# A change to a kernel

A Trainium2 kernel in raw Bass. Each change is traced through the code before it is run; then its result is given, and at the end why.

## The inputs

The reference program's inputs, by name, type and shape:

~~~text
x: float32 [32, 64, 1024]
cond_128: float32 [32, 128]
L0_cond_W0: float32 [128, 128]
L0_cond_b0: float32 [128]
L0_cond_W1: float32 [128, 128]
L0_cond_b1: float32 [128]
L0_cond_W2: float32 [128, 8]
L0_cond_b2: float32 [8]
L0_cond_weight: float32 [8, 64, 64, 1]
L0_cond_bias_k: float32 [8, 64]
L0_ffn_W_base: float32 [1024, 1024]
L0_ffn_gate_W: float32 [8, 1024]
L0_ffn_A: float32 [8, 8, 1024]
L0_ffn_B: float32 [8, 1024, 8]
~~~

## The kernel

This version passes the check below. Parts that the changes do not touch are left out, as marked.

~~~python
import concourse.bass as bass
from concourse import mybir
from contextlib import ExitStack
F32 = mybir.dt.float32
F32R = mybir.dt.float32r
U32 = mybir.dt.uint32
I32 = mybir.dt.int32
ACT = mybir.ActivationFunctionType
ALU = mybir.AluOpType
AX = mybir.AxisListType
P = 128
BATCH, CH, D = 32, 64, 1024
TOK = BATCH * CH
TILES = TOK // P
PAIRS = TILES // 2
KC = D // P
K = 8
E, R = 8, 8
ER = E * R
SCALING = 2.0
HID = 128
GZ = E + ER
OG = P // K // 2
NG = CH // OG
REP = P // K
AGG_BANK = 2
GS = 160
WB = 366
# ... lines 29 to 35 stand in the diff
NCOL = GZ + D
assert sum(WIDTH) == NCOL
SKIP = [GZ, 0, 0]
OUT0 = [0, WIDTH[0] - GZ, WIDTH[0] - GZ + WIDTH[1]]
OUTN = [WIDTH[0] - GZ, WIDTH[1], WIDTH[2]]
# ... lines 41 to 47 left out
PIECES = G * KC // PC
PER_G = KC // PC
WARM = 10
def build(nc, x, xt, wext, wn, bt, small, out):
    x_t = x.rearrange("b c h -> (b c) h").rearrange("(t p) h -> t p h", p=P)
    out_t = out.rearrange("b c h -> (b c) h").rearrange("(t p) h -> t p h", p=P)
    with ExitStack() as ctx:
        def sb(name, shape, dt=F32):
            return ctx.enter_context(nc.sbuf_tensor(name, shape, dt))
        def ps(name):
            return ctx.enter_context(nc.psum_tensor(name, [P, 512], F32))
        def sem(name):
            return ctx.enter_context(nc.semaphore(name))
        def over(name, shape, at, dt=F32):
            return nc.alloc_sbuf_tensor_at(name, shape, dt, offset=at)
# ... lines 63 to 67 left out
        u2 = over("u2", [P, WB], raw_at + 8192)
        u3 = over("u3", [P, WB], raw_at + 9664)
        lora2 = over("lora2", [P, 2, ER], raw_at + 11136)
        late_at = raw_at + 4 * KC * WIDTH[0]
        s_raw = [over(f"s_raw{n}", [P, D // 2], late_at + 2048 * n) for n in range(2)]
        c22 = over("c22", [P, WB], late_at + 4096)
        S_AT = {1: 5568, 2: 19328, 3: 9664, 4: 15232}
        s_hi = {n: over(f"s{n}_hi", [P, D // 2], late_at + at, F32R) for n, at in S_AT.items()}
        s_lo = {n: over(f"s{n}_lo", [P, D // 2], late_at + at + 2048, F32R) for n, at in S_AT.items()}
        zl_hi = over("zl_hi", [P, WB], late_at + S_AT[1], F32R)
        zl_lo = over("zl_lo", [P, WB], late_at + S_AT[1] + 1472, F32R)
        small_at = late_at + 13760
        zg = over("zg", [P, 2, GZ], small_at)
        top2 = over("top2", [P, 2, 8], small_at + 576)
        top2_at = over("top2_at", [P, 2, 8], small_at + 640, U32)
        onehot2 = over("onehot2", [P, 2, 2, E], small_at + 704)
        gate_w = over("gate_w", [P, 2, 2, E], small_at + 960)
        gate2 = over("gate2", [P, 2, E], small_at + 1216)
        ratio2 = over("ratio2", [P, 2, 1], small_at + 1280)
        denom2 = over("denom2", [P, 2, 1], small_at + 1312)
        weight2 = over("weight2", [P, 2, 2], small_at + 1344)
        w_hi = sb("w_hi", [P, KC * NCOL], F32R)
# ... lines 90 to 102 stand in the diff
        par = sb("par", [P, C_ALL])
        b_hi = over("b_hi", [P, D], par_at, F32R)
        b_lo = sb("b_lo", [P, D], F32R)
        xt_raw = sb("xt_raw", [P, 2, D])
        xt_hi = sb("xt_hi", [P, 2, D], F32R)
        xt_lo = sb("xt_lo", [P, 2, D], F32R)
        z_hi = sb("z_hi", [P, NCOL], F32R)
        z_lo = sb("z_lo", [P, NCOL], F32R)
        out_sb = sb("out_sb", [P, 2, D])
# ... lines 112 to 118 stand in the diff
        ones_32 = sb("ones_32", [P, P])
        att_max = sb("att_max", [BATCH, 1])
        att_exp = sb("att_exp", [BATCH, K])
        att_sum = sb("att_sum", [BATCH, 1])
# ... lines 123 to 125 left out
        att_diag = sb("att_diag", [P, OG, TILES])
        ident32 = sb("ident32", [BATCH, BATCH])
        group_mask = sb("group_mask", [P, REP])
        ident = sb("ident", [P, P])
# ... lines 130 to 141 left out
        gate = sb("gate", [P, E])
        lora = sb("lora", [P, ER])
        lora_split = sb("lora_split", [P, 2, ER], F32R)
# ... lines 145 to 152 stand in the diff
        s_ps = ps("s_ps")
        mlp_loaded = sem("mlp_loaded")
        par_loaded = sem("par_loaded")
# ... lines 156 to 162 left out
        consts = sem("consts")
        ones_ready = sem("ones_ready")
        ones32_ready = sem("ones32_ready")
# ... lines 166 to 175 left out
        bias_ready = sem("bias_ready")
        agg_mm = sem("agg_mm")
        agg_ready = sem("agg_ready")
        w0_hi_ready = sem("w0_hi_ready")
# ... lines 180 to 186 stand in the diff
        bias_t_hi_ready = sem("bias_t_hi_ready")
        bias_t_lo_ready = sem("bias_t_lo_ready")
        row_zeroed = sem("row_zeroed")
# ... lines 190 to 209 left out
        tt_mm = sem("tt_mm")
        tt_copied = sem("tt_copied")
        bb_hi = sem("bb_hi")
# ... lines 213 to 225 stand in the diff
        x_lo_ready = sem("x_lo_ready")
        x0_hi_ready = sem("x0_hi_ready")
        x1_hi_ready = sem("x1_hi_ready")
# ... lines 229 to 239 left out
        main_done = sem("main_done")
# ... lines 241 to 243 left out
        agg_banks = [o_ps[1], o_ps[2], t_ps, z_ps[2]]
# ... lines 245 to 249 left out
        T_RAW = {1: 4, 2: 10, 3: 8, 4: 6}
# ... lines 251 to 257 left out
        def x_half(half):
            return slice(half * D // 2, (half + 1) * D // 2)
# ... lines 260 to 269 left out
        def _(sp):
            def load_xt(t, parity):
                sp.dma_start(xt_raw[:, parity, :], xt[t]).then_inc(xt_loaded[parity], 16)
            def load_xn(t, parity):
                sp.dma_start(x_nat[:, parity, :], x_t[t]).then_inc(xn_loaded[parity], 16)
            def load_x01(t, half):
                cols = x_half(half)
                sp.dma_start(xt_raw[:, t, cols], xt[t][:, cols]).then_inc((x0_loaded, x1_loaded)[t][half], 16)
            def load_w(n):
                sp.dma_start(piece(w_raw, n), piece(wext, n)).then_inc(w_loaded[n], 16)
# ... lines 280 to 282 left out
            sp.dma_start(par[:, 0:C_MLP], small[:, 0:C_MLP]).then_inc(mlp_loaded, 16)
# ... lines 284 to 288 left out
            sp.dma_start(par[:, C_MLP:C_ALL], small[:, C_MLP:C_ALL]).then_inc(par_loaded, 16)
            for n in range(PER_G, PIECES):
                load_w(n)
            for half in range(2):
                sp.dma_start(out_sb[half * ER:(half + 1) * ER, 0, :], bt).then_inc(bt_loaded, 16)
            sp.wait_ge(x01_lo_ready, 3)
            load_xt(2, 0)
            sp.wait_ge(w_lo_ready, PER_G)
            sp.wait_ge(g_part_ready, 1)
            load_xn(0, 0)
            load_xn(1, 1)
            def load_wn(n):
                sp.dma_start(w_nat[:, n % NAT, :], wn[n * P:(n + 1) * P, :]).then_inc(wn_loaded[n % NAT], 16)
            for n in range(NAT):
                load_wn(n)
            sp.wait_ge(x01_lo_ready, 4)
            load_xt(3, 1)
            for n in range(NAT, KC):
                sp.wait_ge(r_step, n - NAT + 1)
                load_wn(n)
            def load_rows(t):
                for row, src in ((ROW_HI, bias_t_hi), (ROW_HI + 1, bias_t_lo), (ROW_LO, bias_t_hi)):
                    sp.dma_start(lora_b[row:row + 1, t % 2, :].bitcast(F32),
                                 src[t:t + 1, :].bitcast(F32)).then_inc(row_loaded[t % 2], 16)
            def step(j, parity, keep=False):
                t = 2 * j + parity
                sp.wait_ge(evacuated, G * t)
                if not keep:
# ... lines 317 to 324 stand in the diff
            sp.wait_ge(x_lo_ready, 2)
            load_xt(5, 1)
            for t in range(2):
                sp.wait_ge(late_biased, t + 1)
                sp.dma_start(out_t[t], out_sb[:, t, :]).then_inc(out_stored[t], 16)
            step(1, 1)
            step(2, 0)
            def store(t, lo, hi):
                sp.dma_start(out_t[t][:, lo:hi], out_sb[:, t % 2, lo:hi]).then_inc(out_stored[t % 2], 16)
            for j in range(J0, PAIRS):
                q, e, f = j - J0, 2 * j, 2 * j + 1
                if j < PAIRS - 1:
                    sp.wait_ge(s_added, NS * q + 4)
                    load_xt(e + 2, 0)
                    sp.wait_ge(xx_lo, 2 * q + 1)
                    load_xt(f + 2, 1)
                    for t, at in ((e, 3), (f, 6)):
                        sp.wait_ge(emptied, NO * q + at)
                        store(t, 0, D)
# ... lines 344 to 346 left out
            sp.wait_ge(emptied, done + 2)
            store(e, 0, OUT0[2])
            sp.wait_ge(emptied, done + 4)
            store(f, 0, OUT0[2])
            sp.wait_ge(emptied, done + 5)
            store(f, OUT0[2], D)
            sp.wait_ge(emptied, done + 6)
            store(e, OUT0[2], D)
            sp.wait_ge(out_stored[0], (PAIRS + 1) * 16)
            sp.wait_ge(out_stored[1], (PAIRS + 1) * 16)
        @block.gpsimd
        def _(pool):
            nc.gpsimd.memset(ones[:, :], 1.0).then_inc(consts, 1)
            nc.gpsimd.memset(ones_r[:, :].bitcast(F32), 1.0).then_inc(ones_ready, 1)
            nc.gpsimd.memset(ident32[:, :], 0.0).then_inc(consts, 1)
            nc.gpsimd.memset(group_mask[:, :], 1.0).then_inc(consts, 1)
            nc.gpsimd.memset(ident[:, :], 0.0).then_inc(consts, 1)
            nc.gpsimd.memset(ones_32[:, :], 1.0).then_inc(ones32_ready, 1)
            nc.gpsimd.memset(blk_hi[:, :, :].bitcast(U32), 0).then_inc(zeros_ready, 1)
            nc.gpsimd.memset(blk_lo[:, :, :].bitcast(U32), 0).then_inc(zeros_ready, 1)
            pool.wait_ge(consts, 4)
            nc.gpsimd.affine_select(out=ident32[:, :], in_=ident32[:, :], compare_op=ALU.not_equal, fill=1.0,
                                    base=0, pattern=[[-1, BATCH]], channel_multiplier=1).then_inc(consts, 1)
            nc.gpsimd.affine_select(out=group_mask[:, :], in_=group_mask[:, :], compare_op=ALU.is_ge, fill=0.0,
                                    base=0, pattern=[[-K, REP]], channel_multiplier=1).then_inc(consts, 1)
            pool.wait_ge(consts, 6)
            nc.gpsimd.affine_select(out=group_mask[:, :], in_=group_mask[:, :], compare_op=ALU.is_ge, fill=0.0,
                                    base=K - 1, pattern=[[K, REP]], channel_multiplier=-1).then_inc(consts, 1)
            nc.gpsimd.affine_select(out=ident[:, :], in_=ident[:, :], compare_op=ALU.not_equal, fill=1.0,
                                    base=0, pattern=[[-1, P]], channel_multiplier=1).then_inc(consts, 1)
# ... lines 377 to 392 stand in the diff
                cols = x_half(half)
                act.wait_ge(x1_loaded[half], 16)
                nc.scalar.activation(xt_hi[:, 1, cols], xt_raw[:, 1, cols],
                                     ACT.Copy).then_inc((x1_hi_ready, x_hi_ready)[half], 1)
            def x_high(j, parity, first=False):
                t = 2 * j + parity
                act.wait_ge(xt_loaded[parity], j * 16)
                act.wait_ge(z_done, z_place(0, G - 1) if first else G * (t - 1))
                nc.scalar.activation(xt_hi[:, parity, :], xt_raw[:, parity, :], ACT.Copy).then_inc(x_hi_ready, 1)
            def w_high(n):
                act.wait_ge(w_loaded[n], 16)
                nc.scalar.activation(piece(w_hi, n), piece(w_raw, n), ACT.Copy).then_inc(w_hi_ready, 1)
            def z_high(t, g, first=False):
                act.wait_ge(z_done, z_place(t, g))
                if not first:
                    act.wait_ge(o_done, G * (t - 1) + g + 1)
                nc.scalar.activation(z_cols(z_hi, g), z_at(t, g)[:, 0:WIDTH[g]], ACT.Copy).then_inc(z_hi_ready, 1)
            def block_high(t, parity, first=False):
                if not first:
                    act.wait_ge(o_done, G * (t - 1))
                for s in range(2):
                    rows = slice(CH * s, CH * (s + 1))
                    nc.scalar.activation(blk_hi[rows, parity, rows],
                                         agg[rows, bass.ds(t, 1), :].rearrange("p t c -> p (t c)"),
                                         ACT.Copy).then_inc(blk_hi_ready, 1)
# ... lines 418 to 434 stand in the diff
                nc.scalar.activation(lora_b[0:ER, t % 2, :], t_ps[0:ER, 0:P], ACT.Copy).then_inc(lora_t_ready, 1)
            def t_high(n, h):
                dst, src = (t_hi[n][:, h * 2 * WB:(h + 1) * 2 * WB], T_RAW[n]) if n != 3 else (piece(w_hi, 8 + h), 8)
                nc.scalar.activation(dst, piece(w_raw, src + h), ACT.Copy).then_inc(t_hi_ready, 1)
            def step(j, parity, sums=False):
                t = 2 * j + parity
                z_high(t - 1, 2)
                lora_copy(t - 1)
# ... lines 443 to 450 stand in the diff
                    t_high(2, 0)
                    t_high(2, 1)
                z_high(t, 1)
                ratio_exp(t)
                if sums:
                    act.wait_ge(t_add, 2)
                    t_high(1, 0)
# ... lines 458 to 464 stand in the diff
                act.wait_ge(gate_step, GATE_STEPS * t + 3)
                nc.scalar.activation(ratio[:, 0:1], top[:, 0:1], ACT.Exp, bias=top[:, 1:2],
                                     scale=-1.0).then_inc(ratio_ready, 1)
            def gelu(layer, at):
                act.wait_ge(mlp_mm, layer + 1)
                nc.scalar.activation(act_g[:, layer, :], s_ps[:, BATCH * layer:BATCH * (layer + 1)], ACT.Gelu,
                                     bias=par[:, at:at + 1]).then_inc(mlp_g, 1)
# ... lines 472 to 480 left out
            nc.scalar.activation(att_exp[:, :], s_ps[0:BATCH, 64:64 + K], ACT.Exp, bias=att_max[:, 0:1],
                                 accum_out=att_sum[:, 0:1]).then_inc(att_exped, 1)
# ... lines 483 to 485 left out
            w_high(2 * PER_G)
            for g in range(NG // AGG_BANK):
                act.wait_ge(agg_mm, g + 1)
# ... lines 489 to 504 stand in the diff
            act.wait_ge(bt_loaded, 32)
            nc.scalar.activation(b_hi[:, :], out_sb[:, 0, :], ACT.Copy).then_inc(b_hi_ready, 1)
            z_high(0, 2, first=True)
            x_high(1, 0, first=True)
            z_high(1, 0)
            row_sum(0)
            lora_copy(0)
            block_high(1, 1, first=True)
            row_sum(1)
            z_high(1, 1)
            row_sum(2)
            row_sum(3)
            ratio_exp(1)
# ... lines 518 to 525 stand in the diff
            def ss_high(q, n):
                act.wait_ge(s_added, NS * q + n)
                nc.scalar.activation(s_hi[n][:, :], s_raw[n % 2 if n != 4 else 1][:, :], ACT.Copy).then_inc(s_hi_ready, 1)
            def xx_high(j, parity):
                act.wait_ge(xt_loaded[parity], j * 16)
                nc.scalar.activation(xt_hi[:, parity, :], xt_raw[:, parity, :], ACT.Copy).then_inc(xx_hi, 1)
            def bb_high(t, parity):
                for s in range(2):
                    rows = slice(CH * s, CH * (s + 1))
                    nc.scalar.activation(blk_hi[rows, parity, rows],
                                         agg[rows, bass.ds(t, 1), :].rearrange("p t c -> p (t c)"),
                                         ACT.Copy).then_inc(bb_hi, 1)
            def tt_copy(q, i):
                act.wait_ge(tt_mm, 2 * q + 2)
                cols = slice(P * i, P * (i + 1))
                nc.scalar.activation(lora_t[:, i, :], bank_z[:, cols], ACT.Copy).then_inc(tt_copied, 1)
                nc.scalar.activation(lora_b[0:ER, i, :], bank_z[0:ER, cols], ACT.Copy).then_inc(tt_copied, 1)
            def pair(j, first=False, last=False):
                q = j - J0
                if first:
                    z_high(2 * J0 - 1, 2)
                    lora_copy(2 * J0 - 1)
                    act.wait_ge(z_done, G * 2 * J0)
# ... lines 549 to 558 left out
                if first:
                    act.wait_ge(o_done, G * (2 * J0 - 1) + 1)
                zz_high(q, 1, bank_z[:, 0:WIDTH[0]], 0)
                if first:
                    act.wait_ge(o_done, G * (2 * J0 - 1))
# ... lines 564 to 569 left out
                if first:
                    act.wait_ge(t_lo_ready, 6)
                    ss_high(q, 1)
                    act.wait_ge(o_done, G * 2 * J0)
# ... lines 574 to 582 left out
                nc.scalar.activation(u2[:, :], bank_a[:, 0:WB], ACT.Copy).then_inc(p1_copied, 1)
# ... lines 584 to 594 left out
                if last:
                    act.wait_ge(u_done, NU * q + 3)
                    act.wait_ge(p_done, NP * q + 3)
                    nc.scalar.activation(zl_hi[:, :], c22[:, :], ACT.Copy).then_inc(last_hi, 1)
# ... lines 599 to 615 left out
        def _(dve):
            def x_low(t, half):
                cols = x_half(half)
                nc.vector.tensor_tensor(xt_lo[:, t, cols], xt_raw[:, t, cols],
                                        xt_hi[:, t, cols].bitcast(F32), ALU.subtract).then_inc(x01_lo_ready, 1)
            def w_low(n):
                dve.wait_ge(w0_hi_ready if n < 2 else w_hi_ready, n + 1 if n < 2 else n - 1)
                nc.vector.tensor_tensor(piece(w_lo, n), piece(w_raw, n), piece(w_hi, n).bitcast(F32),
                                        ALU.subtract).then_inc(w_lo_ready, 1)
            def z_low(t, g):
                dve.wait_ge(z_hi_ready, G * t + g + 1)
                nc.vector.tensor_tensor(z_cols(z_lo, g), z_at(t, g)[:, 0:WIDTH[g]], z_cols(z_hi, g).bitcast(F32),
                                        ALU.subtract).then_inc(z_lo_ready, 1)
            def block_low(t, parity):
                dve.wait_ge(blk_hi_ready, 2 * t + 2)
                for s in range(2):
                    rows = slice(CH * s, CH * (s + 1))
                    nc.vector.tensor_tensor(blk_lo[rows, parity, rows],
                                            agg[rows, bass.ds(t, 1), :].rearrange("p t c -> p (t c)"),
                                            blk_hi[rows, parity, rows].bitcast(F32),
                                            ALU.subtract).then_inc(blk_lo_ready, 1)
            def x_low_next(t, parity):
# ... lines 638 to 650 stand in the diff
                nc.vector.scalar_tensor_tensor(logits[:, :], w_gate[:, 0:E], bias[:, bass.ds(t, 1)],
                                               o_ps[0][:, 0:E], ALU.mult, ALU.add).then_inc(gate_step, 1)
                dve.wait_ge(gate_step, base + 1)
                nc.vector.scalar_tensor_tensor(z_a[:, :], w_gate[:, E:GZ], bias[:, bass.ds(t, 1)],
                                               o_ps[0][:, E:GZ], ALU.mult, ALU.add).then_inc(gate_step, 1)
                nc.vector.max(top[:, :], logits[:, :]).then_inc(gate_step, 1)
                dve.wait_ge(ratio_ready, t + 1)
                nc.vector.tensor_scalar(denom[:, :], ratio[:, :], 1.0, 1.0 / SCALING,
                                        ALU.add, ALU.mult).then_inc(gate_step, 1)
# ... lines 660 to 667 left out
                nc.vector.tensor_tensor(weight[:, 1:2], weight[:, 0:1], ratio[:, :],
                                        ALU.mult).then_inc(gate_step, 1)
                dve.wait_ge(gate_step, base + 7)
                nc.vector.tensor_scalar(gate_a[:, :], onehot[:, 0, :], weight[:, 0:1], None,
                                        ALU.mult).then_inc(gate_step, 1)
                dve.wait_ge(gate_step, base + 9)
                nc.vector.scalar_tensor_tensor(gate[:, :], onehot[:, 1, :], weight[:, 1:2], gate_a[:, :],
                                               ALU.mult, ALU.add).then_inc(gate_step, 1)
                dve.wait_ge(gate_step, base + 10)
                nc.vector.tensor_tensor(lora[:, :].rearrange("p (e r) -> p e r", r=R),
                                        z_a[:, :].rearrange("p (e r) -> p e r", r=R),
                                        gate[:, :, None].to_broadcast([P, E, R]),
                                        ALU.mult).then_inc(gate_step, 1)
# ... lines 681 to 683 left out
                nc.vector.tensor_tensor(lora_split[:, 1, :], lora[:, :], lora_split[:, 0, :].bitcast(F32),
                                        ALU.subtract).then_inc(gate_step, 1)
            def add_out(j, parity, first=False, groups=range(G)):
# ... lines 687 to 690 left out
                for g in groups:
                    cols = slice(OUT0[g], OUT0[g] + OUTN[g])
                    dve.wait_ge(main_done, G * t + g + 1)
                    nc.vector.tensor_tensor(out_sb[:, parity, cols], o_ps[g][:, SKIP[g]:SKIP[g] + OUTN[g]],
                                            x_nat[:, parity, cols], ALU.add).then_inc(evacuated, 1)
            def late_bias(t):
                nc.vector.scalar_tensor_tensor(out_sb[:, t, :], w_sum[:, :], bias[:, t:t + 1], out_sb[:, t, :],
                                               ALU.mult, ALU.add).then_inc(late_biased, 1)
            def t_sum(n, h):
                a, b = {1: (8, 4), 3: (10, 8), 2: (10, 4), 4: (6, 10)}[n]
                nc.vector.tensor_tensor(piece(w_raw, T_RAW[n] + h), piece(w_raw, a + h), piece(w_raw, b + h),
                                        ALU.subtract).then_inc(t_add, 1)
            def t_low(n, h):
                dve.wait_ge(t_hi_ready, {1: 0, 2: 2, 4: 4, 3: 6}[n] + h + 1)
                hi, lo = (t_hi[n], t_lo[n]) if n != 3 else (w_hi, w_lo)
                at = slice(h * 2 * WB, (h + 1) * 2 * WB) if n != 3 else slice(KC * FIRST[2] + h * 2 * WB,
                                                                            KC * FIRST[2] + (h + 1) * 2 * WB)
                nc.vector.tensor_tensor(lo[:, at], piece(w_raw, T_RAW[n] + h), hi[:, at].bitcast(F32),
                                        ALU.subtract).then_inc(t_lo_ready, 1)
            def step(j, parity, early=False, late=False, last=False):
# ... lines 711 to 718 stand in the diff
                x_low_next(t + 1, 1 - parity)
# ... lines 720 to 729 stand in the diff
                    t_low(1, 1)
                z_low(t, 1)
                gating(t)
                if early:
# ... lines 734 to 742 left out
            def x0_high(half):
                cols = x_half(half)
                dve.wait_ge(x0_loaded[half], 16)
                nc.vector.tensor_copy(xt_hi[:, 0, cols], xt_raw[:, 0, cols]).then_inc(x0_hi_ready, 1)
# ... lines 747 to 769 left out
            nc.vector.tensor_scalar(att_rep[:, :, :], att_exp[:, None, :].to_broadcast([BATCH, REP, K]),
                                    att_inv[:, 0:1], None, ALU.mult).then_inc(att_step, 1)
            w_low(3)
            dve.wait_ge(att_mm, 1)
            nc.vector.tensor_copy(att_t[:, :], s_ps[:, 96:96 + BATCH]).then_inc(att_step, 1)
            dve.wait_ge(att_step, 4)
            dve.wait_ge(consts, 7)
            for s in range(2):
                rows = slice(CH * s, CH * (s + 1))
                att_s = att_t[rows, :].rearrange("p (t s) -> p t s", s=2)[:, :, s]
                nc.vector.tensor_tensor(att_diag[rows, :, :],
                                        group_mask[rows, OG * s:OG * (s + 1), None].to_broadcast([CH, OG, TILES]),
                                        att_s[:, None, :].to_broadcast([CH, OG, TILES]),
                                        ALU.mult).then_inc(diag_ready, 1)
            nc.vector.tensor_reduce(g_part[:, :],
                                    w_raw[:, 0:KC * WIDTH[0]].rearrange("p (k c) -> p c k", k=KC)[:, 0:GZ, :],
                                    AX.X, ALU.add).then_inc(g_part_ready, 1)
            for n in range(PER_G, 2 * PER_G):
                w_low(n)
            dve.wait_ge(bias_mm, 1)
# ... lines 790 to 806 stand in the diff
            gating(0)
            dve.wait_ge(b_hi_ready, 1)
            nc.vector.tensor_tensor(b_lo[:, :], out_sb[:, 0, :], b_hi[:, :].bitcast(F32),
                                    ALU.subtract).then_inc(b_lo_ready, 1)
            def first_tile_out(g):
                cols = slice(OUT0[g], OUT0[g] + OUTN[g])
                dve.wait_ge(main_done, g + 1)
                nc.vector.tensor_tensor(out_sb[:, 0, cols], o_ps[g][:, SKIP[g]:SKIP[g] + OUTN[g]],
                                        x_nat[:, 0, cols], ALU.add).then_inc(evacuated, 1)
# ... lines 816 to 830 left out
            def zz_low(n, src, g):
                dve.wait_ge(zz_hi, n)
                nc.vector.tensor_tensor(z_cols(z_lo, g), src, z_cols(z_hi, g).bitcast(F32),
                                        ALU.subtract).then_inc(zz_lo, 1)
# ... lines 835 to 840 left out
            def ss_low(q, n):
                dve.wait_ge(s_hi_ready, NS * q + n)
                nc.vector.tensor_tensor(s_lo[n][:, :], s_raw[n % 2 if n != 4 else 1][:, :],
                                        s_hi[n][:, :].bitcast(F32), ALU.subtract).then_inc(s_lo_ready, 1)
            def xx_low(n, parity):
                dve.wait_ge(xx_hi, n)
                nc.vector.tensor_tensor(xt_lo[:, parity, :], xt_raw[:, parity, :],
                                        xt_hi[:, parity, :].bitcast(F32), ALU.subtract).then_inc(xx_lo, 1)
            def bb_low(q, t, parity):
                dve.wait_ge(bb_hi, 4 * q + 2 * parity + 2)
                for s in range(2):
                    rows = slice(CH * s, CH * (s + 1))
                    nc.vector.tensor_tensor(blk_lo[rows, parity, rows],
                                            agg[rows, bass.ds(t, 1), :].rearrange("p t c -> p (t c)"),
                                            blk_hi[rows, parity, rows].bitcast(F32),
                                            ALU.subtract).then_inc(bb_lo, 1)
            def empty(n, bank, parity, g):
                dve.wait_ge(ll_done, n)
                cols = slice(OUT0[g], OUT0[g] + OUTN[g])
                nc.vector.tensor_tensor(out_sb[:, parity, cols], bank[:, SKIP[g]:SKIP[g] + OUTN[g]],
                                        x_nat[:, parity, cols], ALU.add).then_inc(emptied, 1)
            def gating2(q, j, first):
                base = GG * q
                banks = (o_ps[0], bank_f0)
                def biased(i, cols):
                    nc.vector.scalar_tensor_tensor(zg[:, i, cols], w_gate[:, cols], bias[:, bass.ds(2 * j + i, 1)],
                                                   banks[i][:, cols], ALU.mult, ALU.add).then_inc(gg_step, 1)
# ... lines 868 to 879 left out
                nc.vector.tensor_scalar(denom2[:, :, :], ratio2[:, :, :], 1.0, 1.0 / SCALING,
                                        ALU.add, ALU.mult).then_inc(gg_step, 1)
# ... lines 882 to 888 left out
                nc.vector.tensor_tensor(weight2[:, :, 1:2], weight2[:, :, 0:1], ratio2[:, :, :],
                                        ALU.mult).then_inc(gg_step, 1)
                dve.wait_ge(gg_step, base + 12)
                nc.vector.tensor_tensor(gate_w[:, :, :, :], onehot2[:, :, :, :],
                                        weight2[:, :, :, None].to_broadcast([P, 2, 2, E]),
                                        ALU.mult).then_inc(gg_step, 1)
# ... lines 895 to 898 left out
                nc.vector.tensor_tensor(lora2[:, :, :].rearrange("p i (e r) -> p i e r", r=R),
                                        zg[:, :, E:GZ].rearrange("p i (e r) -> p i e r", r=R),
                                        gate2[:, :, :, None].to_broadcast([P, 2, E, R]),
                                        ALU.mult).then_inc(gg_step, 1)
# ... lines 903 to 907 left out
                nc.vector.tensor_tensor(split2[:, :, 1, :], lora2[:, :, :], split2[:, :, 0, :].bitcast(F32),
                                        ALU.subtract).then_inc(gg_step, 1)
            def u_step(out, a, b):
                nc.vector.tensor_tensor(out[:, :], a[:, :], b[:, 0:WB], ALU.add).then_inc(u_done, 1)
            def pair(j, first=False, last=False):
# ... lines 913 to 970 left out
                if last:
                    dve.wait_ge(last_hi, 1)
                    nc.vector.tensor_tensor(zl_lo[:, :], c22[:, :], zl_hi[:, :].bitcast(F32),
                                            ALU.subtract).then_inc(last_lo, 1)
# ... lines 975 to 1000 left out
        def _(pe):
            def z_group(t, parity, g, chunks=range(KC), by_piece=False, bank_free=False):
                if not bank_free:
                    pe.wait_ge(z_lo_ready, G * (t - 1) + g + 1)
# ... lines 1005 to 1015 left out
            def o_group(t, parity, g, bank_free=False, start=True):
                pe.wait_ge(z_hi_ready, G * t + g + 1)
                if g == 0:
                    pe.wait_ge(blk_lo_ready, 2 * (t + 1))
                if not bank_free:
                    pe.wait_ge(evacuated, G * (t - 1) + g + 1)
# ... lines 1022 to 1026 left out
                pe.wait_ge(z_lo_ready, G * t + g + 1)
                nc.tensor.matmul(dst, blk_hi[:, parity, :], z_cols(z_lo, g), start=False, stop=not start,
                                 skip_group_check=True).then_inc(o_done, 1)
            def lora_pair(dst, i, cols):
                nc.tensor.matmul(dst, lora_t[:, i, :], b_hi[:, cols], start=False, stop=False, skip_group_check=True)
                return nc.tensor.matmul(dst, lora_b[:, i, :], b_lo[:, cols], start=False, stop=True,
                                        skip_group_check=True)
            def lora_groups(t):
# ... lines 1035 to 1037 left out
                for g in range(G):
                    cols = slice(OUT0[g], OUT0[g] + OUTN[g])
                    dst = o_ps[g][:, SKIP[g]:SKIP[g] + OUTN[g]]
                    lora_pair(dst, t % 2, cols).then_inc(main_done, 1)
            def transpose_lora(t):
# ... lines 1043 to 1056 stand in the diff
                if sums:
# ... lines 1058 to 1075 stand in the diff
                for _ in range(n):
                    nc.tensor.matmul(t_ps[:, :], ones_r[:, :], ones_r[:, None, :].to_broadcast([P, 4, P]),
                                     start=True, stop=True)
            def mlp_layer(layer, at, x_in):
                nc.tensor.matmul(s_ps[:, BATCH * layer:BATCH * (layer + 1)], par[:, at:at + HID], x_in,
                                 start=True, stop=True).then_inc(mlp_mm, 1)
            def first_z(t, q):
                dst = z_at(t, 0)[:, 0:WIDTH[0]]
                pe.wait_ge(x01_lo_ready, 1 + t + 2 * (q // 2))
                pe.wait_ge(w0_hi_ready if q < 2 else w_hi_ready, q + 1 if q < 2 else q - 1)
                for k in range(PC * q, PC * (q + 1)):
                    nc.tensor.matmul(dst, xt_hi[:, t, k * P:(k + 1) * P], w_cols(w_hi, 0, k),
                                     start=(k == 0), stop=False)
                    nc.tensor.matmul(dst, xt_lo[:, t, k * P:(k + 1) * P], w_cols(w_hi, 0, k), start=False, stop=False)
                pe.wait_ge(w_lo_ready, q + 1)
                for k in range(PC * q, PC * (q + 1)):
                    last = nc.tensor.matmul(dst, xt_hi[:, t, k * P:(k + 1) * P], w_cols(w_lo, 0, k),
                                            start=False, stop=(k == KC - 1))
                if q == PER_G - 1:
                    last.then_inc(z_done, 1)
            pe.wait_ge(ones_ready, 1)
            warm(WARM)
            first_z(0, 0)
            pe.wait_ge(mlp_loaded, 16)
            mlp_layer(0, C_W0, par[:, C_EMB:C_EMB + BATCH])
            first_z(1, 0)
            pe.wait_ge(mlp_g, 1)
            mlp_layer(1, C_W1, act_g[:, 0, :])
            first_z(0, 1)
            pe.wait_ge(mlp_g, 2)
            pe.wait_ge(consts, 1)
            nc.tensor.matmul(s_ps[0:BATCH, 64:64 + K], act_g[:, 1, :], par[:, C_W2:C_W2 + K],
                             start=True, stop=False)
            nc.tensor.matmul(s_ps[0:BATCH, 64:64 + K], ones[:, :], par[0:1, C_B2:C_B2 + K],
                             start=False, stop=True).then_inc(mlp_mm, 1)
            first_z(1, 1)
            first_z(0, 2)
            first_z(1, 2)
            pe.wait_ge(att_step, 3)
            pe.wait_ge(consts, 5)
# ... lines 1116 to 1126 stand in the diff
                mm = nc.tensor.matmul(agg_banks[g // AGG_BANK][:, at:at + OG * TILES],
                                      par[:, C_WL + P * g:C_WL + P * (g + 1)],
                                      att_diag[:, :, :].rearrange("p o t -> p (o t)"), start=True, stop=True)
# ... lines 1130 to 1144 stand in the diff
            pe.wait_ge(ident_ready, 1)
            transpose_lora(0)
            z_group(1, 1, 1, chunks=range(KC - 2, KC), bank_free=True)
            o_group(0, 0, 2, bank_free=True)
            pe.wait_ge(b_lo_ready, 1)
            pe.wait_ge(row_zeroed, 1)
            lora_groups(0)
            z_group(1, 1, 2, chunks=range(PC))
# ... lines 1153 to 1161 stand in the diff
                dst = (bank_z, bank_c)[parity][:, 0:WIDTH[0]]
                for k in chunks:
                    hi = xt_hi[:, parity, k * P:(k + 1) * P]
                    lo = xt_lo[:, parity, k * P:(k + 1) * P]
                    nc.tensor.matmul(dst, hi, w_cols(w_hi, 0, k), start=(k == 0), stop=False)
                    nc.tensor.matmul(dst, hi, w_cols(w_lo, 0, k), start=False, stop=False)
                    mm = nc.tensor.matmul(dst, lo, w_cols(w_hi, 0, k), start=False, stop=(k == KC - 1))
                if k == KC - 1:
                    mm.then_inc(zz_done, 1)
            def x_part(parity, half):
                cols = lambda k: slice((HK * half + k) * P, (HK * half + k + 1) * P)
                return lambda k: (xt_hi[:, parity, cols(k)], xt_lo[:, parity, cols(k)])
# ... lines 1174 to 1197 left out
            def lora_out(bank, parity, g):
                cols = slice(OUT0[g], OUT0[g] + OUTN[g])
                lora_pair(bank[:, SKIP[g]:SKIP[g] + OUTN[g]], parity, cols).then_inc(ll_done, 1)
            def pair(j, first=False, last=False):
                q = j - J0
                if first:
                    pe.wait_ge(x_lo_ready, 2 * J0 - 1)
                    pe.wait_ge(z_lo_ready, G * (2 * J0 - 1) + 1)
# ... lines 1206 to 1230 left out
                if first:
                    pe.wait_ge(z_lo_ready, G * 2 * J0)
# ... lines 1233 to 1236 left out
                if first:
                    pe.wait_ge(evacuated, G * (2 * J0 - 1) + 1)
# ... lines 1239 to 1261 left out
                if first:
                    pe.wait_ge(evacuated, G * 2 * J0)
# ... lines 1264 to 1289 left out
def kernel(**inputs):
    import numpy as np
    import concourse.bacc as bacc
# ... lines 1293 to 1295 left out
    wt = np.concatenate([a["L0_ffn_gate_W"], a["L0_ffn_A"].reshape(ER, D), a["L0_ffn_W_base"]], axis=0).T
    wt = wt.reshape(KC, P, NCOL).transpose(1, 0, 2)
    wext = np.concatenate([wt[:, :, f:f + n].reshape(P, KC * n) for f, n in zip(FIRST, WIDTH)], axis=1)
    bt = a["L0_ffn_B"].transpose(0, 2, 1).reshape(ER, D)
# ... lines 1300 to 1309 left out
    wl = a["L0_cond_weight"].reshape(K, NG, OG, CH).transpose(2, 0, 1, 3).reshape(CH, NG, CH)
    for s in range(2):
        view = small[CH * s:CH * (s + 1), C_WL:C_ALL]
# ... lines 1313 to 1319 stand in the diff
    out = nc.dram_tensor("out_0", (BATCH, CH, D), mb.dt.float32, kind="ExternalOutput").ap()
    build(nc, *aps, out)
    r = run_bass_kernel_spmd(nc, [arrays], core_ids=[0])
    return r.results[0]["out_0"]
~~~

## The check

Each version is built for the chip and then run in the instruction-level simulator with its race detector on. The run must end, and the outputs must be finite and agree with the reference within bounds. A version can fail by a data race, a semaphore race, a deadlock, NaN or inf, wrong values, a read of memory that it has not written, or a refusal by the build. The simulator fills memory that was never written with NaN and refuses most reads of bytes that still belong to an earlier tile. The race detector takes semaphore waits and drains, with what follows from them, as order. Queue order serves between TensorE's matmuls and transposes, except in the row-tile case below; on another engine it does not order a compute instruction's write after an earlier compute instruction's read, whatever the distance. It also counts as data races, when nothing orders them, two engines on one PSUM bank and 32-partition quadrant, reads included; two matmuls from different row tiles of one tiling mode into one bank and quadrant; and two Pool instructions in which different Q7 cores both read or both write the same 16 partitions, the cores being counted from each operand's start partition. A wait on an engine's compute instruction covers its earlier compute instructions. Most reads of SBUF or PSUM bytes last written under another tensor's name are refused, padding included.

## Change 1, to the kernel above

~~~diff
--- before.py
+++ after.py
@@ -29,7 +29,8 @@
 HK = 4
 TS = 256
 ROW_HI, ROW_LO = 64, 96
-NAT = 3
+NAT = 6
+ROWS = TILES + KC
 G = 3
 WIDTH = [364, 366, 366]
 FIRST = [0, 364, 730]
@@ -90,13 +91,11 @@
         w_lo = sb("w_lo", [P, KC * NCOL], F32R)
         nat_at = place()
         w_nat = sb("w_nat", [P, NAT, D])
-        w_sum = over("w_sum", [P, D], nat_at + 8192)
+        w_sum = over("w_sum", [P, D], nat_at + 4 * 3 * D)
         t_hi = {1: sb("t1_hi", [P, HK * WB], F32R), 2: sb("t2_hi", [P, HK * WB], F32R),
                 4: over("t4_hi", [P, HK * WB], nat_at, F32R)}
         t_lo = {1: sb("t1_lo", [P, HK * WB], F32R), 2: sb("t2_lo", [P, HK * WB], F32R),
                 4: over("t4_lo", [P, HK * WB], nat_at + 4 * HK * WB, F32R)}
-        r_col = sb("r_col", [P, KC])
-        r_diag = sb("r_diag", [P, KC, P])
         g_part = sb("g_part", [P, GZ])
         w_gate = sb("w_gate", [P, GZ])
         par_at = place()
@@ -112,7 +111,7 @@
         agg = sb("agg", [P, TILES, CH])
         blk_hi = sb("blk_hi", [P, 2, P], F32R)
         blk_lo = sb("blk_lo", [P, 2, P], F32R)
-        bias = sb("bias", [P, TILES])
+        bias = sb("bias", [P, ROWS])
         act_g = sb("act_g", [P, 2, BATCH])
         ones = sb("ones", [1, BATCH])
         ones_r = sb("ones_r", [P, P], F32R)
@@ -145,8 +144,10 @@
         lora_t = sb("lora_t", [P, 2, P], F32R)
         lora_b = sb("lora_b", [P, 2, P], F32R)
         split2 = sb("split2", [P, 2, 2, ER], F32R)
-        bias_t_hi = sb("bias_t_hi", [TILES, P], F32R)
-        bias_t_lo = sb("bias_t_lo", [TILES, P], F32R)
+        bias_t_hi = sb("bias_t_hi", [ROWS, P], F32R)
+        bias_t_lo = sb("bias_t_lo", [ROWS, P], F32R)
+        bias_t_32 = sb("bias_t_32", [ROWS, P])
+        r_dram = nc.dram_tensor("row_sums", (KC, P), F32, kind="Internal").ap()
         z_ps = [ps(f"z_ps{g}") for g in range(G)]
         o_ps = [ps(f"o_ps{g}") for g in range(G)]
         t_ps = ps("t_ps")
@@ -180,7 +181,6 @@
         w_hi_ready = sem("w_hi_ready")
         w_lo_ready = sem("w_lo_ready")
         g_part_ready = sem("g_part_ready")
-        g_sum_mm = sem("g_sum_mm")
         g_sum_ready = sem("g_sum_ready")
         late_biased = sem("late_biased")
         bias_t_mm = sem("bias_t_mm")
@@ -213,13 +213,12 @@
         bb_lo = sem("bb_lo")
         last_hi = sem("last_hi")
         last_lo = sem("last_lo")
-        row_hi_ready = sem("row_hi_ready")
-        row_lo_ready = sem("row_lo_ready")
         wn_loaded = [sem(f"wn_loaded{n}") for n in range(NAT)]
         r_step = sem("r_step")
-        diag_step = sem("diag_step")
-        sum_mm = sem("sum_mm")
-        sum_ready = sem("sum_ready")
+        rows_copied = sem("rows_copied")
+        sums_spread = sem("sums_spread")
+        sums_out = sem("sums_out")
+        sums_shared = sem("sums_shared")
         b_hi_ready = sem("b_hi_ready")
         b_lo_ready = sem("b_lo_ready")
         x_hi_ready = sem("x_hi_ready")
@@ -317,8 +316,20 @@
                     sp.dma_start(out_t[t - 1], out_sb[:, 1 - parity, :]).then_inc(out_stored[1 - parity], 16)
                 load_xn(t + 1, 1 - parity)
                 load_rows(t + 1)
+            def spread_sums():
+                sp.wait_ge(main_done, 2 * G)
+                r_hi, r_lo = bias_t_hi[TILES:ROWS, :].bitcast(F32), bias_t_lo[TILES:ROWS, :].bitcast(F32)
+                for row, src in ((ROW_HI, r_hi), (ROW_HI + 1, r_hi), (ROW_LO, r_lo)):
+                    sp.dma_start(b_lo[row:row + 1, :].bitcast(F32), src).then_inc(sums_spread, 16)
+            def share_sums():
+                sp.wait_ge(sums_out, 16)
+                sp.dma_start(w_sum[:, :], r_dram.rearrange("n c -> (n c)").partition_broadcast(P)).then_inc(sums_shared, 16)
             sp.wait_ge(bias_t_lo_ready, 1)
+            sp.wait_ge(rows_copied, 1)
+            sp.dma_start(r_dram, bias_t_32[TILES:ROWS, :]).then_inc(sums_out, 16)
+            spread_sums()
             step(0, 1, keep=True)
+            share_sums()
             step(1, 0, keep=True)
             sp.wait_ge(x_lo_ready, 1)
             load_xt(4, 0)
@@ -377,16 +388,9 @@
             nc.gpsimd.iota(expert_i[:, :], pattern=[[1, E]], base=0, channel_multiplier=0).then_inc(consts, 1)
             pool.wait_ge(consts, 9)
             nc.gpsimd.tensor_copy(expert_no[:, :], expert_i[:, :]).then_inc(expert_ready, 1)
-            def diagonal(n):
-                pool.wait_ge(r_step, n + 1)
-                nc.gpsimd.tensor_scalar(r_diag[:, n, :], ident[:, :], r_col[:, n:n + 1], None,
-                                        ALU.mult).then_inc(diag_step, 1)
             pool.wait_ge(consts, 8)
             pool.wait_ge(expert_ready, 1)
             nc.gpsimd.memset(lora_b[ROW_HI:P, :, :].bitcast(U32), 0).then_inc(row_zeroed, 1)
-            pool.wait_ge(row_zeroed, 1)
-            for n in range(KC):
-                diagonal(n)
         @block.scalar
         def _(act):
             def x1_high(half):
@@ -418,17 +422,12 @@
             def row_sum(n):
                 act.wait_ge(wn_loaded[n % NAT], 16 * (n // NAT + 1))
                 nc.scalar.activation(w_nat[:, n % NAT, :], w_nat[:, n % NAT, :], ACT.Copy,
-                                     accum_out=r_col[:, n:n + 1]).then_inc(r_step, 1)
-            def sum_copy(h):
-                act.wait_ge(sum_mm, h + 1)
-                act.wait_ge(main_done, 2 * G)
-                cols = x_half(h)
-                nc.scalar.activation(b_lo[ROW_LO:ROW_LO + 1, cols], s_ps[ROW_LO:ROW_LO + 1, :],
-                                     ACT.Copy).then_inc(row_hi_ready, 1)
-                nc.scalar.activation(b_lo[ROW_HI:ROW_HI + 2, cols], s_ps[ROW_HI:ROW_HI + 2, :],
-                                     ACT.Copy).then_inc(row_hi_ready, 1)
-                nc.scalar.activation(w_sum[:, cols], s_ps[:, :],
-                                     ACT.Copy).then_inc(sum_ready, 1)
+                                     accum_out=bias[:, TILES + n:TILES + n + 1]).then_inc(r_step, 1)
+            def rows_copy():
+                act.wait_ge(bias_t_mm, 1)
+                src = s_ps[0:ROWS, TS:TS + P]
+                nc.scalar.activation(bias_t_hi[:, :], src, ACT.Copy).then_inc(bias_t_hi_ready, 1)
+                nc.scalar.activation(bias_t_32[:, :], src, ACT.Copy).then_inc(rows_copied, 1)
             def lora_copy(t):
                 act.wait_ge(lora_t_mm, t + 1)
                 nc.scalar.activation(lora_t[:, t % 2, :], t_ps[:, 0:P], ACT.Copy).then_inc(lora_t_ready, 1)
@@ -443,8 +442,7 @@
                 x_high(j + parity, 1 - parity)
                 z_high(t, 0)
                 if sums:
-                    row_sum(KC - 1)
-                    sum_copy(0)
+                    rows_copy()
                 block_high(t, parity)
                 if not sums:
                     act.wait_ge(t_add, 6)
@@ -458,7 +456,6 @@
                     t_high(1, 1)
                 else:
                     act.wait_ge(t_add, 8)
-                    act.wait_ge(late_biased, 2)
                     t_high(4, 0)
                     t_high(4, 1)
             def ratio_exp(t):
@@ -489,16 +486,13 @@
                 n = AGG_BANK * OG
                 src = agg_banks[g][:, 0:n * TILES].rearrange("p (o t) -> p t o", o=n)
                 nc.scalar.activation(agg[:, :, n * g:n * (g + 1)], src, ACT.Copy).then_inc(agg_ready, 1)
+            nc.scalar.activation(w_gate[:, :], z_ps[2][:, GS:GS + GZ], ACT.Copy).then_inc(g_sum_ready, 1)
             act.wait_ge(zeros_ready, 2)
             act.wait_ge(agg_ready, NG // AGG_BANK)
             block_high(0, 0, first=True)
             for n in range(2 * PER_G + 1, PIECES):
                 w_high(n)
             z_high(0, 1, first=True)
-            act.wait_ge(g_sum_mm, 1)
-            act.wait_ge(bias_t_mm, 1)
-            nc.scalar.activation(bias_t_hi[:, :], s_ps[0:TILES, TS:TS + P], ACT.Copy).then_inc(bias_t_hi_ready, 1)
-            nc.scalar.activation(w_gate[:, :], s_ps[:, GS:GS + GZ], ACT.Copy).then_inc(g_sum_ready, 1)
             act.wait_ge(consts, 8)
             nc.scalar.activation(ident_r[:, :], ident[:, :], ACT.Copy).then_inc(ident_ready, 1)
             ratio_exp(0)
@@ -518,8 +512,8 @@
             row_sum(4)
             row_sum(5)
             row_sum(6)
+            row_sum(KC - 1)
             step(1, 0, sums=True)
-            sum_copy(1)
             step(1, 1)
             def zz_high(q, n, src, g):
                 nc.scalar.activation(z_cols(z_hi, g), src, ACT.Copy).then_inc(zz_hi, 1)
@@ -638,13 +632,10 @@
                 dve.wait_ge(x_hi_ready, t)
                 nc.vector.tensor_tensor(xt_lo[:, parity, :], xt_raw[:, parity, :],
                                         xt_hi[:, parity, :].bitcast(F32), ALU.subtract).then_inc(x_lo_ready, 1)
-            def row_low(h):
-                cols = x_half(h)
-                dve.wait_ge(row_hi_ready, 2 * h + 1)
-                dve.wait_ge(sum_ready, h + 1)
-                nc.vector.tensor_tensor(b_lo[ROW_LO:ROW_LO + 1, cols], s_ps[ROW_LO:ROW_LO + 1, :],
-                                        b_lo[ROW_LO:ROW_LO + 1, cols].bitcast(F32),
-                                        ALU.subtract).then_inc(row_lo_ready, 1)
+            def rows_low():
+                dve.wait_ge(bias_t_hi_ready, 1)
+                nc.vector.tensor_tensor(bias_t_lo[:, :], s_ps[0:ROWS, TS:TS + P], bias_t_hi[:, :].bitcast(F32),
+                                        ALU.subtract).then_inc(bias_t_lo_ready, 1)
             def gating(t):
                 base = GATE_STEPS * t
                 dve.wait_ge(o_done, G * t + 1)
@@ -711,8 +702,7 @@
                 t = 2 * j + parity
                 z_low(t - 1, 2)
                 if late:
-                    row_low(1)
-                    dve.wait_ge(sum_ready, 2)
+                    dve.wait_ge(sums_shared, 16)
                     late_bias(0)
                     dve.wait_ge(evacuated, 2 * G)
                     late_bias(1)
@@ -720,10 +710,11 @@
                 if early:
                     t_sum(3, 0)
                 z_low(t, 0)
+                if early:
+                    rows_low()
                 block_low(t, parity)
                 add_out(j - 1 + parity, 1 - parity, first=early)
                 if early:
-                    row_low(0)
                     t_sum(3, 1)
                 else:
                     t_low(1, 0)
@@ -790,17 +781,13 @@
             for s in range(2):
                 rows = slice(CH * s, CH * (s + 1))
                 src = s_ps[rows, 128:128 + BATCH].rearrange("p (t s) -> p t s", s=2)[:, :, s]
-                nc.vector.tensor_copy(bias[rows, :], src).then_inc(bias_ready, 1)
+                nc.vector.tensor_copy(bias[rows, 0:TILES], src).then_inc(bias_ready, 1)
             z_low(0, 0)
             w_low(2 * PER_G)
             block_low(0, 0)
             for n in range(2 * PER_G + 1, PIECES):
                 w_low(n)
             z_low(0, 1)
-            dve.wait_ge(bias_t_hi_ready, 1)
-            dve.wait_ge(g_sum_ready, 1)
-            nc.vector.tensor_tensor(bias_t_lo[:, :], s_ps[0:TILES, TS:TS + P], bias_t_hi[:, :].bitcast(F32),
-                                    ALU.subtract).then_inc(bias_t_lo_ready, 1)
             dve.wait_ge(expert_ready, 1)
             dve.wait_ge(bias_ready, 2)
             dve.wait_ge(g_sum_ready, 1)
@@ -1043,14 +1030,10 @@
                 pe.wait_ge(gate_step, GATE_STEPS * (t + 1))
                 nc.tensor.matmul(t_ps[:, 0:P], lora_split[:, :, :].rearrange("p a c -> p (a c)"), ident_r[:, :],
                                  start=True, stop=True).then_inc(lora_t_mm, 1)
-            def row_sums(h):
-                if h > 0:
-                    pe.wait_ge(sum_ready, h)
-                    pe.wait_ge(row_lo_ready, h)
-                pe.wait_ge(diag_step, 4 * (h + 1))
-                nc.tensor.matmul(s_ps[:, :], ones_32[:, :],
-                                 r_diag[:, 4 * h:4 * (h + 1), :].rearrange("p n c -> p (n c)"),
-                                 start=True, stop=True).then_inc(sum_mm, 1)
+            def rows_up():
+                pe.wait_ge(r_step, KC)
+                nc.tensor.matmul(s_ps[0:ROWS, TS:TS + P], bias[:, :], ident[:, :],
+                                 start=True, stop=True).then_inc(bias_t_mm, 1)
             def step(j, parity, sums=False, late=False):
                 t = 2 * j + parity
                 pe.wait_ge(x_lo_ready, t - 1)
@@ -1058,18 +1041,16 @@
                     z_group(t, parity, 0, chunks=range(PC))
                     transpose_lora(t - 1)
                     z_group(t, parity, 0, chunks=range(PC, KC), bank_free=True)
+                    rows_up()
                 else:
                     z_group(t, parity, 0)
                 o_group(t - 1, 1 - parity, 2)
                 if late:
-                    pe.wait_ge(row_lo_ready, 2)
-                    pe.wait_ge(row_hi_ready, 4)
+                    pe.wait_ge(sums_spread, 48)
                 lora_groups(t - 1)
                 z_group(t, parity, 1)
                 o_group(t, parity, 0)
                 z_group(t, parity, 2)
-                if sums:
-                    row_sums(1)
                 o_group(t, parity, 1)
                 transpose_lora(t)
             def warm(n):
@@ -1116,11 +1097,14 @@
             nc.tensor.matmul(s_ps[:, 96:96 + BATCH], att_rep[:, :, :].rearrange("b o k -> b (o k)"),
                              ident32[:, :], start=True, stop=True).then_inc(att_mm, 1)
             first_z(0, 3)
+            first_z(1, 3)
             pe.wait_ge(att_step, 4)
             pe.wait_ge(par_loaded, 16)
             nc.tensor.matmul(s_ps[:, 128:128 + BATCH], par[0:K, C_BK:C_BK + P], att_t[0:K, :],
                              start=True, stop=True).then_inc(bias_mm, 1)
-            first_z(1, 3)
+            pe.wait_ge(ones32_ready, 1)
+            pe.wait_ge(g_part_ready, 1)
+            nc.tensor.matmul(z_ps[2][:, GS:GS + GZ], ones_32[:, :], g_part[:, :], start=True, stop=True)
             pe.wait_ge(diag_ready, 2)
             for g in range(NG):
                 at = g % AGG_BANK * OG * TILES
@@ -1130,15 +1114,10 @@
                 if g % AGG_BANK == AGG_BANK - 1:
                     mm.then_inc(agg_mm, 1)
             z_group(0, 0, 1, by_piece=True, bank_free=True)
-            pe.wait_ge(bias_ready, 2)
-            pe.wait_ge(ones32_ready, 1)
-            pe.wait_ge(consts, 8)
-            nc.tensor.matmul(s_ps[0:TILES, TS:TS + P], bias[:, :], ident[:, :], start=True, stop=True).then_inc(bias_t_mm, 1)
-            pe.wait_ge(g_part_ready, 1)
-            nc.tensor.matmul(s_ps[:, GS:GS + GZ], ones_32[:, :], g_part[:, :], start=True, stop=True).then_inc(g_sum_mm, 1)
             pe.wait_ge(agg_ready, NG // AGG_BANK)
             pe.wait_ge(z_lo_ready, 1)
             o_group(0, 0, 0, bank_free=True)
+            pe.wait_ge(g_sum_ready, 1)
             z_group(0, 0, 2, by_piece=True, bank_free=True)
             o_group(0, 0, 1, bank_free=True)
             z_group(1, 1, 1, chunks=range(KC - 2))
@@ -1153,9 +1132,6 @@
             o_group(1, 1, 0)
             z_group(1, 1, 2, chunks=range(PC, KC), bank_free=True)
             o_group(1, 1, 1)
-            pe.wait_ge(g_sum_ready, 1)
-            pe.wait_ge(bias_t_lo_ready, 1)
-            row_sums(0)
             step(1, 0, sums=True)
             step(1, 1, late=True)
             def z_zero(parity, chunks):
@@ -1313,7 +1289,7 @@
         for g in range(NG):
             view[:, P * g + CH * s:P * g + CH * (s + 1)] = wl[:, g]
     xt = a["x"].reshape(TILES, P, KC, P).transpose(0, 3, 2, 1).reshape(TILES, P, D)
-    nc = bacc.Bacc("TRN2", target_bir_lowering=False, num_devices=1)
+    nc = bacc.Bacc("TRN2", target_bir_lowering=False, num_devices=1, dynamic_dma_scratch_size=1024)
     arrays = {"x_in": a["x"], "xt_in": xt, "wext_in": wext, "wn_in": a["L0_ffn_W_base"], "bt_in": bt, "small_in": small}
     arrays = {k: np.ascontiguousarray(v) for k, v in arrays.items()}
     aps = [nc.dram_tensor(k, v.shape, mb.dt.from_np(v.dtype), kind="ExternalInput").ap() for k, v in arrays.items()]
~~~

### Trace

1. Hunks in diff order.
- Constants: NAT 3→6, ROWS = 16 + 8 = 24.
- `w_sum` moves to nat_at + 12288; `r_col` and `r_diag` go.
- `bias` becomes [128, 24].
- `bias_t_hi`/`bias_t_lo` become [24, 128]; `bias_t_32` and DRAM `r_dram` [8, 128] are new.
- Semaphores: `g_sum_mm`, `row_*_ready`, `diag_step`, `sum_mm`, `sum_ready` go; `rows_copied`, `sums_spread`, `sums_out`, `sums_shared` come.
- SP: store to `r_dram`, `spread_sums`, `share_sums`.
- Pool: diagonals go.
- ACT: `row_sum` accumulates into `bias` columns 16..23; `rows_copy` replaces `sum_copy`; `late_biased` wait goes; `w_gate` is copied from z_ps[2]; `row_sum(7)` moves forward.
- DVE: `rows_low` replaces `row_low`; late wait on `sums_shared`; bias copy into columns 0..15; old `bias_t_lo` block goes.
- PE: `rows_up` replaces `row_sums`; waits on `sums_spread`; bias matmul after `first_z(1, 3)`; the g_part sum goes to z_ps[2][:, 160:232] before the agg matmuls.
- Host: scratch size 1024.

2. Space. `w_nat` grows 3 × 4096 = 12288 bytes per partition, `r_col` and `r_diag` return 32 + 4096, `bias` adds 32, `bias_t_32` adds 512: net +8672. The scratch argument falls to 1024; the Trainium skill gives 16 KiB as the SWDGE carveout, and no printed DMA is issued from Pool. The total cannot be formed from the printed lines. No refusal follows.

3. Overlays at nat_at. `t_hi[4]` covers bytes 0..5856, `t_lo[4]` 5856..11712, `w_sum` 12288..16384 (slot 3 of `w_nat`). `w_sum` and the t4 pair are now disjoint, so the removed `late_biased` wait is not missed for them. Is the t4 pair, over slots 0..2, written after the `row_sum` accesses? PE waits `r_step` 8, then increments `bias_t_mm`, and ACT waits `bias_t_mm` 1 in `rows_copy`. Closed. The `w_sum` DMA follows `rows_copied` → store → `sums_out` 16, which also covers `row_sum(3)`.

4. Loading with six slots. n = 0..5 go out at once; n = 6 waits `r_step` 1 and n = 7 waits `r_step` 2. `row_sum(6)` waits `wn_loaded[0]` 32, `row_sum(7)` waits `wn_loaded[1]` 32. Each slot's second load is issued after the first was consumed. Counts agree.

5. `rows_up` operands: `bias[:, :]` [128, 24], `ident` [128, 128], output s_ps[0:24, 256:384], all fp32, one bank. Were `bias` columns 0..15 written and ordered? DVE waits `bias_ready` 2 before gating; `ratio_exp(0)` on ACT waits `gate_step` 3, and the row sums follow, so `r_step` 8 carries it. `ident` is covered by ACT's `consts` 8. Row 16 + n, column p holds the sum of output column 128n + p, so flattening [8, 128] gives the right 1024 order.

6. Does SP deadlock? `spread_sums` waits `main_done` 6 before `step(0, 1)`. Six needs `lora_groups(1)` inside PE's `step(1, 0)`, which needs xt(2), xt(3) and x_nat 0 and 1, all issued earlier, and `r_step` 8, whose loads were issued earlier. `rows_copied` needs `rows_up` and, ahead of it on ACT, xt(3), issued earlier. PE waits `sums_spread` 48 = 3 × 16 in `step(1, 1)` after SP could issue all three. Row 65 takes r_hi, row 96 r_lo, matching `bias_t_lo` and `bias_t_hi` in `lora_b`. No cycle in the printed lines. The copy from [8, 128] to [1, 1024] has equal element counts; whether the builder wants equal shapes is not settled here.

7. Readers of s_ps after `rows_up`. ACT runs:
`nc.scalar.activation(bias_t_hi[:, :], src, ACT.Copy).then_inc(bias_t_hi_ready, 1)`
`nc.scalar.activation(bias_t_32[:, :], src, ACT.Copy).then_inc(rows_copied, 1)`
Both read s_ps[0:24, 256:384], one bank, quadrant 0. DVE's `rows_low` does `dve.wait_ge(bias_t_hi_ready, 1)` and then reads `s_ps[0:ROWS, TS:TS + P]`. Is the second ACT read ordered against the DVE read? The wait is met when the first copy completes. `rows_copied` is waited only by `sp.wait_ge(rows_copied, 1)`. Before `rows_low` DVE does `z_low(2, 0)`, whose `z_hi_ready` 7 comes from an ACT instruction before both copies. `block_low`, which waits on a later ACT instruction, stands after `rows_low`. In the other direction ACT does not wait for `bias_t_lo_ready` before its second copy. So nothing orders them. The removed code waited `g_sum_ready` 1 (or `sum_ready`), raised by ACT's last read of the bank, before DVE read it. The Trainium skill's PSUM page says that two engines reading one bank and quadrant collide, reads included. This is a bank conflict, and the two reads become free to run at the same moment, when `bias_t_hi_ready` rises.

8. The moved g_part sum. PE writes z_ps[2][:, 160:232], then runs the agg loop. OG = 128 // 8 // 2 = 8, OG × TILES = 128, NG = 8. For g = 7, at = 128 and the bank is agg_banks[3] = z_ps[2], so columns 128..255 are written with `start=True`. Is the sum read before that? ACT copies `w_gate` only after the agg loop with its `agg_mm` waits, 4 at the last. So `w_gate` receives agg columns 160..231 in place of the gate sums. The values are finite and ordered, but wrong, and enter every logit. In s_ps those columns were free after the bias at 128..159; in z_ps[2] they are not. This shows only when outputs are compared.

9. Other new accesses. `z_group(0, 0, 2)` follows PE's `g_sum_ready` 1, so ACT has finished with z_ps[2]. `late_bias` waits `sums_shared` 16, the full increment of its one DMA. `b_lo` rows are overwritten after `main_done` 6, so `lora_groups(0)` and `lora_groups(1)` have read them. `rows_copy` reads 24 partitions from 0, legal for ACT.

10. Weighing. Two faults stand. Step 8 gives wrong finite values on every schedule but is met only at the final comparison. Step 7 is an unordered pair of ACT and DVE reads of s_ps, quadrant 0, which the race detector meets during the run at tile 2. The data race is expected to be reported first, with wrong values behind it.

Verdict before the run: it fails with a data race (chance of passing: 3 in 100).

### Result

The version failed with a data race.

~~~text
PsumBankConflict: PSUM bank conflict (core 0): DVE READ(s_ps) and the earlier Activation READ(s_ps) both use PSUM bank 7, partitions 0-31, and nothing orders them: the earlier instruction is Activation instruction #51 and engine DVE is only synchronized with Activation instructions through #50.
Prior Instruction I-381 : ACT Activation out=[dt.float32@bias_t_32_set:[[128, 24], [1, 128]]] in=[dt.float32@s_ps_set+256:[[512, 24], [1, 128]], 0, 1, 0] func=ActivationFunctionType.Copy  update:S[rows_copied]++1
Current Instruction I-793 : DVE TensorTensor wait:S[bias_t_hi_ready]>=1 out=[dt.float32r@bias_t_lo_set:[[128, 24], [1, 128]]] in=[dt.float32@s_ps_set+256:[[512, 24], [1, 128]], dt.float32@bias_t_hi_set:[[128, 24], [1, 128]]] op=AluOpType.subtract  update:S[bias_t_lo_ready]++1
~~~

## Trying a fix

Step 7 found it: ACT #51, I-381 into `bias_t_32`, against DVE I-793, which waits only through #50, on bank 7, partitions 0-31. `rows_low` needs `rows_copied` 1. Step 8's overwrite also needs curing: `GS` must clear columns 0..255 of `z_ps[2]`.

~~~diff
--- before.py
+++ after.py
@@ -25,5 +25,5 @@
 REP = P // K
 AGG_BANK = 2
-GS = 160
+GS = 256
 WB = 366
 HK = 4
@@ -635,4 +635,5 @@
             def rows_low():
                 dve.wait_ge(bias_t_hi_ready, 1)
+                dve.wait_ge(rows_copied, 1)
                 nc.vector.tensor_tensor(bias_t_lo[:, :], s_ps[0:ROWS, TS:TS + P], bias_t_hi[:, :].bitcast(F32),
                                         ALU.subtract).then_inc(bias_t_lo_ready, 1)
~~~

`rows_copied` rises with ACT's second read, which waits for nothing from `rows_low`, so the pair is ordered without a cycle. With `GS` 256 the gate sums occupy columns 256..327, inside the 512-column bank and past the aggregation's 0..255; `z_group(0, 0, 2)` still waits `g_sum_ready`. The remaining risk is a later fault that the stopped run hid, in the `w_sum` or `b_lo` transfers, or a left-out use of `GS`. A pass is likely. Chance of passing: 86 in 100.

The patched version passed the check.

The run confirms that both edits together pass; the patched version was not run on a chip. The patch cures the race: `rows_low` now starts after ACT's second read. It gives up only the overlap of those two reads, which was the hazard. With the new wait, `dve.wait_ge(bias_t_hi_ready, 1)` is redundant. No run tested `GS = 256` alone, and the printed code shows no further place to mend.

## Why change 1 failed

The rule comes from the Trainium skill's PSUM page: two engines may not use one PSUM bank and 32-partition quadrant unordered, reads included. The old code waited on `g_sum_ready`, raised after ACT's last read of `s_ps` there, before DVE read it.

A second rule covers `GS`: a matmul with `start=True` replaces the data at its output columns, so a result must be copied before, or lie outside, every later such write.

A chip would likely be harmed by the race (not run): ACT can run its second copy just as DVE is released, and that page measures read-with-read collisions as an error with mostly wrong data.

The trace in hindsight. Step 7 decided it: it named both ACT reads, the wait that covers only the first, and the DVE read.

One step is false. Step 2 says "net +8672"; 12288 − 4096 − 32 + 32 + 512 gives +8704. Nothing rested on that sum.

Step 8 recounts correctly: columns 160..231 lie inside the g = 7 write at 128..255. This fault did not show in the failing run, which stopped at the race. The patched version lacks it, since `GS = 256` puts the sums at 256..327. That it alone would give wrong values is not run.

Step 6 left open whether a [8, 128] source may fill a [1, 1024] row. The failing build reached the simulator and the patched version kept the line and passed, so that is settled, as is the unformed space total of step 2.

To carry over. When a change gives one engine a second read of a PSUM bank, check that the other engine's access to the same bank and quadrant is ordered against both reads: it waits for the last of them, or a read that it does not wait for waits for it. When a result moves to another bank, compare its columns with every later write there before its copy.
